# A change to a kernel

A Trainium2 kernel in raw Bass. Each change is traced through the code before it is run; then its result is given, and at the end why.

## The inputs

From the reference program:

~~~python
kernel_name = 'mk_gnn_resnorm_d4_gnn_r16_5b4d64'
~~~

The reference program's inputs, by name, type and shape:

~~~text
x: float32 [3125, 256]
src: int32 [100000]
dst: int32 [100000]
edge_attr_4: float32 [100000, 4]
edge_attr_8: float32 [100000, 8]
edge_weight: float32 [100000]
node_vec: float32 [3125]
L0_gnn_Wq: float32 [256, 256]
L0_gnn_bq: float32 [256]
L0_gnn_Wk: float32 [256, 256]
L0_gnn_bk: float32 [256]
L0_gnn_Wv: float32 [256, 256]
L0_gnn_bv: float32 [256]
L0_gnn_Wt: float32 [2, 8]
L0_gnn_bt: float32 [8]
L0_gnn_Wo: float32 [256, 256]
L0_gnn_bo: float32 [256]
L1_gnn_w1_s: float32 [64, 64]
L1_gnn_w1_v: float32 [64, 64]
L1_gnn_wsc_s: float32 [64, 64]
L1_gnn_wsc_v: float32 [64, 64]
L1_gnn_w2_s: float32 [128, 64]
L1_gnn_w2_v: float32 [128, 64]
L1_gnn_fc_w1: float32 [8, 64]
L1_gnn_fc_w2: float32 [64, 64]
L1_gnn_fc_w3: float32 [64, 256]
L1_gnn_g_s: float32 [64]
L1_gnn_g_v: float32 [64]
L2_gnn_Wq: float32 [256, 256]
L2_gnn_bq: float32 [256]
L2_gnn_Wk: float32 [256, 256]
L2_gnn_bk: float32 [256]
L2_gnn_Wv: float32 [256, 256]
L2_gnn_bv: float32 [256]
L2_gnn_Wo: float32 [256, 256]
L2_gnn_bo: float32 [256]
L3_gnn_W1: float32 [256, 256]
L3_gnn_b1: float32 [256]
L3_gnn_W2: float32 [256, 256]
L3_gnn_b2: float32 [256]
~~~

## The kernel

This version passes the check below. Parts that the changes do not touch are left out, as marked.

~~~python
from contextlib import ExitStack
import numpy as np
import concourse.bass as bass
from concourse import mybir
F32 = mybir.dt.float32
I32 = mybir.dt.int32
BF16 = mybir.dt.bfloat16
ALU = mybir.AluOpType
ACT = mybir.ActivationFunctionType
AX = mybir.AxisListType
P = 128
N_NODES = 3125
N_EDGES = 100000
D = 256
H = 8
DH = D // H
HC = DH + 1
AC = H * HC
MUL = 64
EC = 784
E_PAD = P * EC
NT = (N_NODES + P - 1) // P
LAST = N_NODES - (NT - 1) * P
NB = NT + 1
PAD_KEY = NB * P - 1
Q = 4
ME = Q * P
NM = (E_PAD + NB * (ME - 1)) // ME
U = 4
NM += -NM % U
NMA = NM + 4
NEG = -1.0e30
LN_EPS = 1e-5
CREDIT = U
class Macro:
    def __init__(self, i, off, before=0, per=U):
        self.i, self.off, self.before, self.per = i, off, before, per
        self.u, self.v = off % per, off % 2
    def done(self, lag=0):
        return self.i * self.per + (self.off + 1 + CREDIT - lag + self.before)
    def turns(self, n, lag=0):
        return self.i * n + ((self.off // self.per + 1 - lag) * n + self.before // self.per * n)
    def index(self):
        return self.i * self.per + self.off
class Chain:
    def __init__(self, engine, sem):
        self.e, self.sem, self.n, self.i, self.per, self.at = engine, sem, 0, 0, 0, 0
    def __call__(self, ins):
        ins.then_inc(self.sem, 1)
        self.n += 1
        return self.n
    def wait(self, n=None):
        self.e.wait_ge(self.sem, self.i * self.per + (self.n if n is None else n))
    def enter(self, i, per):
        self.i, self.per, self.at = i, per, self.n
    def leave(self, times):
        assert self.n - self.at == self.per, (self.n - self.at, self.per)
        self.n = self.at + self.per * times
        self.i = self.per = 0
def top(ap):
    return ap.bitcast(BF16)[..., 1::2]
def bcast(ap, axis, shape):
    return ap.unsqueeze(axis).to_broadcast(shape)
def gnn_kernel(nc, io, out):
    ctx = ExitStack()
    with ctx:
        def sb(name, shape, dt=F32):
            return ctx.enter_context(nc.sbuf_tensor(name, shape, dt))
        def sem(name):
            return ctx.enter_context(nc.semaphore(name))
        def dram(name, shape, dt=F32):
            return nc.dram_tensor(name, shape, dt, kind="Internal").ap()
        WD, WS = 4, 16
# ... lines 74 to 81 left out
        ident = sb("ident", [P, P])
        ones = sb("ones", [P, P])
        tri = sb("tri", [P, P])
        x_sb = sb("x_sb", [P, NB, D])
# ... lines 86 to 99 left out
        ps = ctx.enter_context(nc.psum_tensor("ps", [P, 8, 512], F32))
        sems = {}
        credits = []
        def S(name):
            if name not in sems:
                sems[name] = sem(name)
            return sems[name]
        T = nc.tensor
        V = nc.vector
        A = nc.scalar
        G = nc.gpsimd
        s_bar = sem("s_bar")
        the_vchain = Chain(None, S("c_vector"))
        def vchain(e):
            the_vchain.e = e
            return the_vchain
        bars = [0]
        programs = {k: [] for k in ("sync", "gpsimd", "scalar", "vector", "tensor")}
        def phase(**fns):
            bars[0] += 1
            meet = 5 * bars[0]
            for name, todo in programs.items():
                todo.append((fns.get(name), meet))
        ai = acc_raw[:, :, :].rearrange("p a b -> p (a b)")
        FREE = {"at": 0}
        def scratch(cols, dt=F32, shape=None):
            at = FREE["at"]
            FREE["at"] += cols
            assert FREE["at"] <= NB * (AC + D), FREE["at"]
            v = ai[:, at:at + cols]
            return v if dt == F32 else v.bitcast(dt)
# ... lines 131 to 150 left out
        RH = 8
        jcmp = big[0:1, :]
        def consts_vector(e):
            c = vchain(e)
            c(V.memset(zero, 0.0))
            c(V.memset(x_sb[:, NT - 1:NB, :], 0.0))
            c(V.memset(zero26, 0.0))
            c(V.memset(ones[:, :], 1.0))
            e.wait_ge(S("s_iota"), 4)
            c(V.tensor_scalar(ident[:, :], iota[:, :], pcol[:, 0:1], None, ALU.is_equal))
            c(V.tensor_scalar(tri[:, :], iota[:, :], pcol[:, 0:1], None, ALU.is_gt))
            fill = gat[:, :, :, :].rearrange("p a b c -> p (a b c)")
# ... lines 163 to 173 left out
        FR = NMA
        assert (NMA * ME // P) % FR == 0
        def consts_sync(e):
            x_in = io["x"]
            e.wait_ge(S("c_vector"), 2)
            e.dma_start(x_sb[:, 0:NT - 1, :],
                        x_in[0:(NT - 1) * P, :].rearrange("(j p) d -> p j d", p=P)).then_inc(S("s_x"), 16)
            e.dma_start(x_sb[0:LAST, NT - 1, :], x_in[(NT - 1) * P:N_NODES, :]).then_inc(S("s_x"), 16)
            fill = gat[:, :, :, :].rearrange("p a b c -> p (a b c)")
            n = 0
# ... lines 184 to 191 left out
        def consts_gpsimd(e):
            G.iota(iota[:, :], [[1, P]], base=0, channel_multiplier=0,
                   allow_small_or_imprecise_dtypes=True).then_inc(S("s_iota"), 1)
            G.iota(iota26[:, :], [[1, NB]], base=0, channel_multiplier=0,
                   allow_small_or_imprecise_dtypes=True).then_inc(S("s_iota"), 1)
            G.iota(pcol[:, :], [[1, 1]], base=0, channel_multiplier=1,
                   allow_small_or_imprecise_dtypes=True).then_inc(S("s_iota"), 1)
            G.iota(jcmp[:, 0:NMA], [[1, NMA]], base=0, channel_multiplier=0,
                   allow_small_or_imprecise_dtypes=True).then_inc(S("s_iota"), 1)
        phase(sync=consts_sync, vector=consts_vector, gpsimd=consts_gpsimd)
        def sort(k):
# ... lines 203 to 206 left out
            def load(e):
                e.dma_start(key_i, key_in).then_inc(s_in, 16)
                e.dma_start(idx_i, idx_in).then_inc(s_in, 16)
                if k == "d":
                    e.dma_start(ew, io["edge_weight"]).then_inc(s_in, 16)
            def place(e):
# ... lines 213 to 233 left out
                e.wait_ge(S(f"s_tot_{k}"), 1)
                c(V.tensor_copy(tot, ps[:, 0, 0:NB]))
                c(V.tensor_copy(offs, ps[:, 1, 0:NB]))
                c.wait()
                c(V.tensor_scalar(tot_i, tot, float(ME - 1), None, ALU.add))
# ... lines 239 to 271 left out
            def totals(e):
                e.wait_ge(S(f"s_cnt_{k}"), 1)
                T.matmul(ps[:, 0, 0:NB], ones[:, :], cnt, start=True, stop=True)
                T.matmul(ps[:, 1, 0:NB], tri[:, :], cnt, start=True, stop=True).then_inc(S(f"s_tot_{k}"), 1)
            return load, place, totals
        def write_by_dst():
# ... lines 278 to 286 left out
                def turn(i, at_i):
                    for h in range(2):
                        if at_i is not None:
                            e.wait_ge(slot_of[h], at_i * (16 * RH) + 16 * RH)
                        at = i * (2 * RH) + h * RH
                        for w, col in parts:
                            o = rr[:, h, :, w]
                            if w == 0:
                                o = o.bitcast(I32)
                            A.activation(o, col[:, bass.ds(at, RH)], ACT.Copy).then_inc(S("s_ring_d"), 1)
                        A.activation(pring[:, h * RH:(h + 1) * RH], pos_i[:, bass.ds(at, RH)], ACT.Copy)\
                            .then_inc(S("s_ring_d"), 1)
# ... lines 299 to 325 left out
            def attrs(e, i, g, before=None):
                if before is not None:
                    e.wait_ge(put[g], before)
                    e.sem_inc(S("s_sp"), 1)
                for w0, w1, name in ((2, 6, "edge_attr_4"), (6, 14, "edge_attr_8")):
                    e.dma_start(rr[:, g, :, w0:w1], io[name][:, bass.ds(i, group), :]).then_inc(came[g], 16)
            def fill(e, i, g, before=None):
                if before is not None:
                    e.wait_ge(put[g], before)
                for w in range(2):
                    A.activation(rr[:, g, :, w], by_src[:, w, bass.ds(i, group)], ACT.Copy)\
                        .then_inc(filled[g], 1)
                A.activation(pr[:, g * group:(g + 1) * group], by_src[:, 2, bass.ds(i, group)].bitcast(I32), ACT.Copy)\
                    .then_inc(filled[g], 1)
            def ahead(fn):
                def go(e, i, u):
                    if u >= 2:
                        g = u - 2
                        at = e.snap(i * (2 * group) + (2 + g) * group)
                        fn(e, at, g, i * n + n)
                return go
            def write(e, i, u):
                if u >= 2:
                    return
                e.wait_ge(filled[u], i * 3 + 3)
                e.sem_inc(S("s_gp"), 1)
                e.wait_ge(came[u], i * 32 + 32)
                e.sem_inc(S("s_gp"), 1)
                for t in range(group):
                    e.indirect_dma_start(
                        out=recs["s"], out_offset=bass.IndirectOffsetOnAxis(
                            ap=pr[:, u * group + t:u * group + t + 1], axis=0),
                        in_=rr[:, u, t, :], in_offset=None).then_inc(put[u], 16)
            def written(e):
                for g in range(2):
                    e.wait_ge(put[g], n * (NM // U))
                    e.sem_inc(S("s_gp"), 1)
            def first(fn):
                return lambda e: [fn(e, g * group, g) for g in range(2)]
            return dict(sync=(first(attrs), ahead(attrs), lambda e: [e.wait_ge(came[g], 32 * (NM // U + 1)) for g in range(2)]),
                        scalar=(first(fill), ahead(fill), None),
                        gpsimd=(None, write, written))
        oh_wide = gat[0:1, :, :, :].rearrange("p a b c -> p (a b c)")
        load, place, totals = sort("d")
        phase(sync=load, vector=place, tensor=totals)
        fill_ring, scatter = write_by_dst()
        load, place, totals = sort("s")
        phase(sync=load, vector=place, tensor=totals, scalar=fill_ring, gpsimd=scatter)
        work = sb("work", [P, 3072])
        xs = work[:, 0:1024].rearrange("p (u c) -> p u c", u=2)
        xt = work[:, 1024:2048].rearrange("p (u c) -> p u c", u=2)
        stage = work[:, 2048:3072].rearrange("p (u c) -> p u c", u=2)
        def stages(tag, *names, credit=CREDIT):
            made = {}
            for n in names:
                made[n] = sem(f"{tag}_{n}")
                credits.append((made[n], credit))
            return made
        def row_bcast(src):
            return src.partition_broadcast(P)
        tile_sems = stages("tile", "copy", "turn", "xt", "mm", "evac")
        s_w = sem("tile_w")
        s_out = [sem(f"tile_out{u}") for u in range(2)]
        credits += [(one, 1) for one in s_out]
        s_ready = sem("tile_ready")
        rounds = {"all": 0, "out": 0, "loads": 0}
        def project(tag, n_chunks, zin, loads, groups, evac, out_dma=None, prepare=None, prep_ws=None):
            s, before = tile_sems, NB * rounds["all"]
            kept = NB * rounds["out"]
            rounds["all"] += 1
            rounds["out"] += out_dma is not None
            ready = rounds["all"]
            rounds["loads"] += 16 * len(loads)
            loaded = rounds["loads"]
            wide = n_chunks * P
            def load(e):
                for dst_ap, src_ap in loads:
                    e.dma_start(dst_ap, src_ap).then_inc(s_w, 16)
                if out_dma is not None:
                    with e.Fori(0, NB // 2) as i:
                        for u in range(2):
                            m = Macro(i, u, before, 2)
                            at = e.snap(m.index())
# ... lines 409 to 413 left out
            def copies(e):
                e.wait_ge(s_ready, ready)
                with e.Fori(0, NB // 2) as i:
                    for u in range(2):
                        m = Macro(i, u, before, 2)
                        e.wait_ge(s["turn"], m.done(2))
                        G.tensor_copy(xs[:, u, 0:wide], zin[:, bass.ds(m.index(), 1), 0:wide])\
                            .then_inc(s["copy"], 1)
            def tensor(e):
                e.wait_ge(s_w, loaded)
                e.wait_ge(s_ready, ready)
                with e.Fori(0, NB // 2) as i:
                    for u in range(2):
                        m = Macro(i, u, before, 2)
                        e.wait_ge(s["copy"], m.done())
                        e.wait_ge(s["xt"], m.done(2))
                        for c in range(n_chunks):
                            last = T.transpose(ps[:, u, c * P:(c + 1) * P], xs[:, u, c * P:(c + 1) * P],
                                               ident[:, :])
                        last.then_inc(s["turn"], 1)
                        e.wait_ge(s["xt"], m.done())
                        e.wait_ge(s["evac"], m.done(2))
                        for b, c0, c1, terms in groups:
                            for n, (c, w) in enumerate(terms):
                                last = T.matmul(ps[:, 2 + 2 * u + b, c0:c1], xt[:, u, c * P:(c + 1) * P], w,
                                                start=(n == 0), stop=(n == len(terms) - 1))
                        last.then_inc(s["mm"], 1)
            def scalar(e):
                with e.Fori(0, NB // 2) as i:
                    for u in range(2):
                        m = Macro(i, u, before, 2)
                        e.wait_ge(s["turn"], m.done())
                        e.wait_ge(s["mm"], m.done(2))
                        A.activation(xt[:, u, 0:wide], ps[:, u, 0:wide], ACT.Copy).then_inc(s["xt"], 1)
            def vector(e):
                c = vchain(e)
# ... lines 450 to 456 left out
                with e.Fori(0, NB // 2) as i:
                    for u in range(2):
                        m = Macro(i, u, before, 2)
                        e.wait_ge(s["mm"], m.done())
                        if out_dma is not None:
                            e.wait_ge(s_out[u], Macro(i, u, kept, 2).turns(16, 1) + 1)
                        evac(e, m, ps[:, 2 + 2 * u:4 + 2 * u, :], stage[:, u, :]).then_inc(s["evac"], 1)
            phase(sync=load, gpsimd=copies, tensor=tensor, scalar=scalar, vector=vector)
        def store_rows(table, width):
            def go(e, m, src):
                t = table.rearrange("(j p) c -> j p c", p=P)
                return e.dma_start(t[bass.ds(m, 1)].rearrange("a p c -> p (a c)"), src[:, 0:width])
            return go
        junk = acc_raw[:, :, 0:D]
        def rstd(e, c, s_act, n, stat, scale, tmp):
            c(V.tensor_scalar(tmp, stat, scale, LN_EPS, ALU.mult, ALU.add))
            c.wait()
            e.sem_inc(s_act[0], 1)
            e.wait_ge(s_act[1], n)
            c(V.reciprocal(stat, tmp))
            c.wait()
        def layernorm(tag, before=None, after=None, roots=()):
# ... lines 479 to 483 left out
            def vector(e):
                c = vchain(e)
                n = 0
                if before:
                    n = before(e, c, s_act)
                x = x_sb[:, :, :]
                c(V.tensor_reduce(mean, x, AX.X, ALU.add))
                c.wait()
# ... lines 492 to 495 left out
                c(V.tensor_tensor(junk, x, x, ALU.mult))
                c.wait()
                c(V.tensor_reduce(var, junk, AX.X, ALU.add))
                c.wait()
                rstd(e, c, s_act, n + 1, var, 1.0 / D, tmp)
                c(V.tensor_tensor(x, x, bcast(var, 2, [P, NB, D]), ALU.mult))
                c.wait()
                if after:
                    after(e, c)
            def scalar(e):
                for n, t in enumerate(todo):
                    e.wait_ge(s_act[0], n + 1)
                    A.activation(t, t, ACT.Sqrt).then_inc(s_act[1], 1)
            return vector, scalar
        def macro_loops(ahead, first, body, after=None, start=0, side=None):
            def go(e):
                for m in range(ahead):
                    first(e, Macro(0, m))
                if side and side[0]:
                    side[0](e)
                for m in range(start):
                    body(e, lambda lag, m=m: Macro(0, m + lag))
                with e.Fori(0, NM // U) as i:
                    for u in range(U):
                        body(e, lambda lag, i=i, u=u + start: Macro(i, u + lag))
                        if side:
                            side[1](e, i, u)
                if side and side[2]:
                    side[2](e)
                if after:
                    after(e)
            return go
        iota4 = bcast(iota[:, :], 1, [P, Q, P])
        def attention(L, k, table):
            timed = L == 0
            only = ("ln", "mt", "dg", "mb", "td", "tx", "warm") if timed else ("s3", "st", "sp", "me")
            s = stages(f"a{L}", "oh", "tr", "oht", "qx", "prod", "mq", "f", "ef", "p", "pv", "sum", "flush", *only)
            if not timed:
                s_hm, s_hr = sem(f"a{L}_hm"), sem(f"a{L}_hr")
                credits.append((s_hr, 3))
            s_rec = [sem(f"a{L}_rec{u}") for u in range(U)]
            s_gat = [sem(f"a{L}_gat{u}") for u in range(U)]
            s_go = sem(f"a{L}_go")
            cB = sem(f"a{L}_cB")
            AHEAD = 3
            START = 1
            side = write_by_src() if timed else {}
            acc = acc_raw[:, :, 0:AC]
            r_sb = rec[k]
            oht = xs
            prod = big[:, 0:Q * D].rearrange("p (q c) -> p q c", q=Q)
            pvb = big[:, Q * D:Q * D + 2 * Q * AC].rearrange("p (u q c) -> p u q c", u=2, q=Q)
            col = lambda a, n: small[:, a:a + n]
            v4 = lambda a: a.rearrange("p (q h) -> p q h", q=Q)
            td, ab, sg, ln = (col(a, 4) for a in (0, 4, 8, 12))
            sc, t1, t2, sm = (col(a, 32) for a in (32, 64, 96, 128))
            ff = [col(a, 8) for a in (184, 416)]
            mq, mn, dd, mx = (col(a, 8) for a in (160, 168, 176, 192))
            mr = small[0:H, 200:201]
            warm = small[:, 280:281]
            dg = small[0:H, 208:216]
            r1 = col(224, 32)
            s3 = small[:, 288:336].bitcast(BF16)
            st3 = small[:, 336:400].bitcast(BF16)
            nh = [work[:, c:c + 256].bitcast(BF16) for c in (2048, 1024)]
            sel = small[:, 400:416].bitcast(BF16)
            bigI = work[:, 2304:2368].bitcast(BF16)
            identb = work[:, 2368:2432].bitcast(BF16)
            w0, w1, bt4 = rows[:, 0:8], rows[:, 8:16], rows[:, 16:48]
            bank7 = ps[:, 7, :]
            psQ = [ps[:, 1 + 2 * v * timed:3 + 2 * v * timed, :].rearrange("p b c -> p (b c)")
                   for v in range(2)]
            psO = [ps[:, 5 + v if timed else 3, 0:AC] for v in range(2)]
            times = bank7[:, 280:280 + 3 * Q].rearrange("p (q t) -> p q t", t=3)
            tp = rows[:, 64:64 + 3 * NB // 2].bitcast(BF16).rearrange("p (j t) -> p j t", t=3)
            tps = small[:, 256:268].rearrange("p (q t) -> p q t", t=3)
            turned = ps[:, 0, 0:Q * P // 2].bitcast(BF16)
            q_lag, o_lag = (2, 2) if timed else (1, 1)
            r = recs[k].rearrange("(m p q) w -> m p (q w)", p=P, q=Q)
            def sync_a(e, m):
                at = e.snap(m.index())
                e.wait_ge(s["mq" if timed else "prod"], m.done(U))
                e.sem_inc(S("s_sp"), 1)
                e.dma_start(r_sb[:, m.u, :, :].rearrange("p q w -> p (q w)"),
                            r[bass.ds(at, 1)].rearrange("a p c -> p (a c)")).then_inc(s_rec[m.u], 16)
            def sync(e):
                if timed:
                    wt = io["L0_gnn_Wt"]
                    e.dma_start(w0, row_bcast(wt[0])).then_inc(S("s_wt"), 16)
                    e.dma_start(w1, row_bcast(wt[1])).then_inc(S("s_wt"), 16)
                    for q in range(Q):
                        e.dma_start(bt4[:, q * H:(q + 1) * H], row_bcast(io["L0_gnn_bt"])).then_inc(S("s_wt"), 16)
                    e.dma_start(deg[:, :], io["node_vec"]).then_inc(S("s_wt"), 16)
                if timed:
                    e.wait_ge(s_go, 1)
                macro_loops(AHEAD, sync_a, lambda e, M: sync_a(e, M(AHEAD)), start=START, side=side.get("sync"))(e)
            def pool_a(e, m):
                e.wait_ge(s_rec[m.u], m.turns(16))
                e.sem_inc(S("s_gp"), 1)
                e.wait_ge(s["pv"], m.done(U))
                e.sem_inc(S("s_gp"), 1)
                for q in range(Q):
                    e.indirect_dma_start(
                        out=gat[:, m.u, q, :], out_offset=None, in_=table,
                        in_offset=bass.IndirectOffsetOnAxis(ap=r_sb[:, m.u, q, 0:1].bitcast(I32), axis=0),
                    ).then_inc(s_gat[m.u], 16)
            def pool(e):
                side_work = side.get("gpsimd")
                if timed:
                    macro_loops(AHEAD, pool_a, lambda e, M: pool_a(e, M(AHEAD)), start=START, side=side_work)(e)
                else:
                    def turn(e, M):
                        pool_a(e, M(AHEAD))
                        e.wait_ge(s_gat[M(0).u], M(0).turns(64))
                        weight_values(e, M(0), G)
                    macro_loops(AHEAD, pool_a, turn, start=START)(e)
            def transposes(e, m):
                e.wait_ge(s["oh"], m.done())
                e.wait_ge(s["oht"], m.done(1))
                for q in range(Q):
                    last = T.transpose(turned[:, q * P:(q + 1) * P], top(oh[:, m.u, q, :]), identb)
                last.then_inc(s["tr"], 1)
            def queries(e, m, some=range(Q), j=None):
                j = bucket(e, m) if j is None else j
                if some[0] == 0:
                    e.wait_ge(s["oht"], m.done())
                    e.wait_ge(s["prod"], m.done(q_lag))
                for q in some:
                    o = top(oht[:, m.v, q * P:(q + 1) * P])
                    to = psQ[m.v][:, q * D:(q + 1) * D]
                    T.matmul(to, o, qp[:, bass.ds(j, 1), 0:D], start=True, stop=False)
                    T.matmul(to, o, qp[:, bass.ds(j, 1), D:2 * D], start=False, stop=False)
                    last = T.matmul(to, o, top(qz[:, bass.ds(j, 1), :]), start=False, stop=True)
                if some[-1] == Q - 1:
                    last.then_inc(s["qx"], 1)
            def node_times(e, m):
                j = bucket(e, m)
                e.wait_ge(s["oht"], m.done())
                e.wait_ge(s["td"], m.done(1))
                e.wait_ge(s["f"], m.done(2))
                for q in range(Q):
                    last = T.matmul(times[:, q, :], top(oht[:, m.v, q * P:(q + 1) * P]), tp[:, bass.ds(j, 1), :],
                                    start=True, stop=True)
                last.then_inc(s["tx"], 1)
            def maxima(e, m, z=None, ahead=None):
                if timed:
                    e.wait_ge(s["mq"], m.done())
                    T.transpose(bank7[0:H, 16:16 + P], mq, ident[:, :]).then_inc(s["mt"], 1)
                    if z:
                        sums(e, z, range(2))
                    e.wait_ge(s["dg"], m.done())
                    T.matmul(bank7[:, 144:144 + H], ones[0:H, :], dg, start=True, stop=True).then_inc(s["mb"], 1)
                else:
                    j = bucket(e, ahead)
                    e.wait_ge(s["s3"], m.done())
                    T.transpose(bank7[0:96, 192:256].bitcast(BF16), s3, identb).then_inc(s["st"], 1)
                    e.wait_ge(s["sp"], m.done())
                    for h in range(H):
                        e.wait_ge(s_hr, m.i * (U * H) + (m.off * H + h + 1))
                        node_scores(h, 4 + h % 3, m.v)
                        if h % 2:
                            queries(e, ahead, range(h // 2, h // 2 + 1), j)
                    e.wait_ge(s["mq"], m.done())
                    for q in range(Q):
                        last = T.matmul(bank7[:, 152 + q * H:160 + q * H], oht[:, m.v, q * P:(q + 1) * P], mn,
                                        start=True, stop=True)
                    last.then_inc(s["me"], 1)
            def sums(e, m, some=range(Q)):
                if some[0] == 0:
                    e.wait_ge(s["p"], m.done())
                    e.wait_ge(s["pv"], m.done())
                    e.wait_ge(s["flush"], m.done(o_lag))
                for q in some:
                    last = T.matmul(psO[m.v], oh[:, m.u, q, :], pvb[:, m.v, q, :], start=(q == 0), stop=(q == Q - 1))
                if some[-1] == Q - 1:
                    last.then_inc(s["sum"], 1)
            def node_scores(h, b, v):
                for q in range(Q):
                    c = q * H + h
                    T.matmul(ps[:, b, q * P:(q + 1) * P], sel[0:96, c:c + 1].to_broadcast([96, P]),
                             st3[0:96, :], start=(q == 0), stop=False)
                T.matmul(ps[:, b, :], bigI, nh[v], start=False, stop=True).then_inc(s_hm, 1)
            def tensor(e):
                e.wait_ge(s_go, 1)
                transposes(e, Macro(0, 0))
                if timed:
                    node_times(e, Macro(0, 0))
                queries(e, Macro(0, 0))
                transposes(e, Macro(0, 1))
                if timed:
                    node_times(e, Macro(0, 1))
                if timed:
                    queries(e, Macro(0, 1))
                    maxima(e, Macro(0, 0))
                    transposes(e, Macro(0, 2))
                    node_times(e, Macro(0, 2))
                    queries(e, Macro(0, 2))
                else:
                    maxima(e, Macro(0, 0), ahead=Macro(0, 1))
                    transposes(e, Macro(0, 2))
                def turn(e, M):
                    if timed:
                        maxima(e, M(1), M(0))
                        sums(e, M(0), range(2, 3))
                        transposes(e, M(3))
                        sums(e, M(0), range(3, Q))
                        node_times(e, M(3))
                        queries(e, M(3))
                    else:
                        maxima(e, M(1), ahead=M(2))
                        transposes(e, M(3))
                        sums(e, M(0))
                macro_loops(0, None, turn, start=START)(e)
            def evac(e, m):
                e.wait_ge(s["tr"], m.done())
                e.wait_ge(s["qx"] if timed else s["me"], m.done(2))
                if not timed:
                    A.activation(nh[m.v], turned, ACT.Identity, scale=-1.0, bias=1.0)
                A.activation(oht[:, m.v, :], turned, ACT.Copy).then_inc(s["oht"], 1)
            def log_times(e, m):
                e.wait_ge(s["td"], m.done())
                A.activation(ln, ab, ACT.Ln, scale=1.0 / 3600.0, bias=1.0).then_inc(s["ln"], 1)
            def preload(e, m):
                e.wait_ge(s["warm"], m.done(1))
                A.activation(warm, ones[:, 0:1], ACT.Exp).then_inc(s["warm"], 1)
            def act(e, m):
                if not timed:
                    e.wait_ge(s["st"], m.done())
                    A.activation(st3[0:96, :], bank7[0:96, 192:256].bitcast(BF16), ACT.Copy).then_inc(s["sp"], 1)
                e.wait_ge(s["f"], m.done())
                e.wait_ge(s["sum"], m.done(2))
                A.activation(pvb[:, m.v, :, :].rearrange("p q (h c) -> p q h c", c=HC)[:, :, :, DH],
                             v4(sm), ACT.Exp).then_inc(s["p"], 1)
                A.activation(ff[m.v], dd, ACT.Exp).then_inc(s["ef"], 1)
# ... lines 730 to 742 left out
                def turn(e, M):
                    if timed:
                        preload(e, M(1))
                        evac(e, M(3))
                        act(e, M(1))
                        log_times(e, M(2))
                    else:
                        act(e, M(1))
                        evac(e, M(3))
                macro_loops(0, None, turn, start=START, side=side.get("scalar"))(e)
            def one_hot(e, m, q):
                if q == 0:
                    e.wait_ge(s_rec[m.u], m.turns(16))
                    e.wait_ge(s["sum"], m.done(U))
                ins = V.tensor_scalar(oh[:, m.u, q, :], iota[:, :], r_sb[:, m.u, q, 1:2], None, ALU.is_equal)
                if q == Q - 1:
                    ins.then_inc(s["oh"], 1)
            def bucket(e, m):
                return e.value_load(jmap[k][0:1, bass.ds(m.index(), 1)], min_val=0, max_val=NB - 1)
# ... lines 762 to 784 left out
            def score_timed(c, e, a, z, nxt, b, y):
# ... lines 786 to 788 left out
                if z:
                    weight_values(e, z)
                e.wait_ge(s["prod"], a.done())
                k_sc = c(V.tensor_reduce(sc, prod.rearrange("p q (h c) -> p (q h) c", c=DH), AX.X, ALU.add))
                more = times_1(c, e, b)
                next(more)
# ... lines 795 to 809 left out
                e.wait_ge(s["mt"], a.done())
                k_mr = c(V.tensor_reduce(mr, bank7[0:H, 16:16 + P], AX.X, ALU.max))
                next(more)
                one_hot(e, nxt, 1)
                c.wait(k_mr)
                V.tensor_scalar(dg, ident[0:H, 0:H], mr, None, ALU.mult).then_inc(s["dg"], 1)
                next(more)
                one_hot(e, nxt, 2)
                next(more)
                mj = m_run[:, bass.ds(ja, 1), :]
                e.wait_ge(s["mb"], a.done())
                k_mn = c(V.tensor_tensor(mn, mj, bank7[:, 144:144 + H], ALU.max))
                one_hot(e, nxt, 3)
                c.wait(k_mn)
# ... lines 824 to 829 left out
            def score_plain(c, e, a, _z, nxt, _b, y):
                e.wait_ge(s["qx"], a.done())
                multiply(e, a)
                jy = bucket(e, y) if y else None
                e.wait_ge(s["prod"], a.done())
                k_sc = c(V.tensor_reduce(sc, prod.rearrange("p q (h c) -> p (q h) c", c=DH), AX.X, ALU.add))
                one_hot(e, nxt, 0)
                c.wait(k_sc)
# ... lines 838 to 850 left out
                for h in range(H):
                    e.wait_ge(s_hm, a.i * (U * H) + (a.off * H + h + 1))
                    V.tensor_reduce(mx[:, h:h + 1], ps[:, 4 + h % 3, :], AX.X, ALU.max)\
                        .then_inc(s_hr, 1)
                mj = m_run[:, bass.ds(ja, 1), :]
# ... lines 856 to 861 left out
                e.wait_ge(s["me"], a.done())
                c(V.tensor_tensor(v4(sm), v4(sc), v4(bank7[:, 152:184]), ALU.subtract))
                c.wait(k_dd)
                V.tensor_scalar(mj, mn, 1.0, None, ALU.mult).then_inc(s["f"], 1)
            def multiply(e, m):
                e.wait_ge(s_gat[m.u], m.turns(64))
                V.tensor_tensor(prod, psQ[m.v].rearrange("p (q c) -> p q c", q=Q), gat[:, m.u, :, 0:D],
                                ALU.mult).then_inc(s["prod"], 1)
            def weight_values(e, m, engine=V):
                e.wait_ge(s["p"], m.done())
                pw = pvb[:, m.v, :, :].rearrange("p q (h c) -> p q h c", c=HC)
                gv = gat[:, m.u, :, D:2 * D].rearrange("p q (h c) -> p q h c", c=DH)
                engine.tensor_tensor(pw[:, :, :, 0:DH], gv, pw[:, :, :, DH:HC].to_broadcast([P, Q, H, DH]),
                                ALU.mult).then_inc(s["pv"], 1)
            def rescale(c, e, m, j):
                aj = acc[:, bass.ds(j, 1), :].rearrange("p a (h c) -> p (a h) c", c=HC)
                e.wait_ge(s["ef"], m.done())
                e.wait_ge(s["flush"], m.done(1))
                return c(V.tensor_tensor(aj, aj, bcast(ff[m.v], 2, [P, H, HC]), ALU.mult))
            def add_sums(c, e, m, j, k_fl):
                aj = acc[:, bass.ds(j, 1), :].rearrange("p a (h c) -> p (a h) c", c=HC)
                c.wait(k_fl)
                e.wait_ge(s["sum"], m.done())
                V.tensor_tensor(aj, aj, psO[m.v].rearrange("p (h c) -> p h c", c=HC), ALU.add).then_inc(s["flush"], 1)
            def dve(e):
                c = vchain(e)
                c(V.memset(acc, 0.0))
                c(V.memset(m_run[:, :, :], NEG))
                c(V.tensor_copy(identb, ident[:, :]))
                if not timed:
                    c(V.tensor_scalar(qz[:, :, :], qz[:, :, :], DH ** -0.5, None, ALU.mult))
# ... lines 893 to 928 left out
                def turn(e, M):
                    c = Chain(e, cB)
                    z = M(START)
                    c.n = first + (z.off - START) * per
                    c.enter(z.i, U * per)
                    score(c, e, M(1 + START), z, M(AHEAD + START), M(2 + START), M(START - 1))
                    assert c.n - c.at == per, (L, c.n - c.at)
# ... lines 936 to 939 left out
        def halves(w):
            return w.rearrange("(c p) n -> p c n", p=P)
        def qkv(tag, L, table):
            loads = []
            for n, x in enumerate("qkv"):
                loads.append((wk[:, :, n * D:(n + 1) * D], halves(io[f"L{L}_gnn_W{x}"])))
                loads.append((rows[:, n * D:(n + 1) * D], row_bcast(io[f"L{L}_gnn_b{x}"])))
            groups = [(0, 0, D, [(c, wk[:, c, 0:D]) for c in range(2)]),
                      (1, 0, 2 * D, [(c, wk[:, c, D:3 * D]) for c in range(2)])]
            def evac(e, m, pp, st):
                V.tensor_tensor(qz[:, bass.ds(m.index(), 1), :], pp[:, 0, 0:D], rows[:, 0:D], ALU.add)
                return V.tensor_tensor(st, pp[:, 1, :], rows[:, D:3 * D], ALU.add)
            project(tag, 2, x_sb, loads, groups, evac, store_rows(table, 2 * D))
        def add_to_x(e, m, pp, st):
            xj = x_sb[:, bass.ds(m.index(), 1), :]
            return V.tensor_tensor(xj, xj, pp[:, 0, 0:D], ALU.add)
        def out_proj(tag, L, prepare=None):
            def prep(e, c):
                if prepare:
                    prepare(e, c)
            def bias(e, c):
                c(V.tensor_tensor(x_sb[:, :, :], x_sb[:, :, :], bcast(rows[:, 0:D], 1, [P, NB, D]), ALU.add))
            loads = [(wk[:, :, 0:D], halves(io[f"L{L}_gnn_Wo"])), (rows[:, 0:D], row_bcast(io[f"L{L}_gnn_bo"]))]
            project(tag, 2, qz, loads, [(0, 0, D, [(c, wk[:, c, 0:D]) for c in range(2)])], add_to_x,
                    prepare=prep, prep_ws=bias)
        acc4 = acc_raw[:, :, 0:AC].rearrange("p j (h c) -> p j h c", c=HC)
        qz4 = qz[:, :, :].rearrange("p j (h c) -> p j h c", c=DH)
        def softmax_over_edges():
            gmax = small[:, 0:H]
            F = big[:, 0:NT * H]
# ... lines 970 to 992 left out
            def scalar(e):
                e.wait_ge(S("n0_f"), 1)
                A.activation(F, F, ACT.Exp).then_inc(S("n0_e"), 1)
            def tensor(e):
                e.wait_ge(S("n0_f"), 2)
                T.matmul(ps[:, 7, 0:H], ones[:, :], part, start=True, stop=True).then_inc(S("n0_z"), 1)
            phase(vector=vector, scalar=scalar, tensor=tensor)
        qkv("p0", 0, kv0)
# ... lines 1001 to 1007 left out
        def layer1():
            wy = wts[:, 0:2 * 2 * P].rearrange("p (c n) -> p c n", c=2)
            def w_blocks(c, sel_):
                return wy[:, c, sel_ * P:(sel_ + 1) * P]
# ... lines 1012 to 1020 left out
            def split(e, c):
                c(V.tensor_copy(qz[:, :, 0:MUL], x_sb[:, :, 0:MUL]))
                for d in range(3):
                    c(V.tensor_copy(qz[:, :, (d + 1) * MUL:(d + 2) * MUL], x_sb[:, :, MUL + d::3]))
                c.wait()
            def evac(e, m, pp, st):
                V.tensor_scalar(qz[:, bass.ds(m.index(), 1), :].rearrange("p a (c n) -> p (a c) n", c=2),
                                pp[:, :, P:2 * P], y_scale, None, ALU.mult)
                return V.tensor_scalar(st[:, 0:D].rearrange("p (c n) -> p c n", c=2), pp[:, :, 0:P],
                                       y_scale, None, ALU.mult)
            def clear(e):
                V.memset(wts[:, 0:4 * P], 0.0).then_inc(w_zero, 1)
                e.wait_ge(w_zero, 1)
# ... lines 1034 to 1056 left out
            def sync_a(e, m):
                i = e.snap(m.index())
                e.wait_ge(s["msg"], m.done(U))
                e.sem_inc(S("s_sp"), 1)
                r = recs["s"].rearrange("(m p q) w -> m p (q w)", p=P, q=Q)
                e.dma_start(r_sb[:, m.u, :, :].rearrange("p q w -> p (q w)"),
                            r[bass.ds(i, 1)].rearrange("a p c -> p (a c)")).then_inc(s_rec[m.u], 16)
            def sync(e):
                for dst_ap, name in ((fc1, "fc_w1"), (fc2, "fc_w2"), (fc3, "fc_w3")):
                    e.dma_start(dst_ap, io[f"L1_gnn_{name}"]).then_inc(S("e1_fc"), 16)
                macro_loops(3, sync_a, lambda e, M: sync_a(e, M(3)))(e)
            def pool_a(e, m):
                e.wait_ge(s_rec[m.u], m.turns(16))
                e.sem_inc(S("s_gp"), 1)
                e.wait_ge(s["msg"], m.done(U))
                e.sem_inc(S("s_gp"), 1)
                for q in range(Q):
                    e.indirect_dma_start(
                        out=rows_y[m.u][:, q, :], out_offset=None, in_=y1,
                        in_offset=bass.IndirectOffsetOnAxis(ap=r_sb[:, m.u, q, 0:1].bitcast(I32), axis=0),
                    ).then_inc(s_gat[m.u], 16)
            def transposes(e, m):
                e.wait_ge(s_rec[m.u], m.turns(16))
                e.wait_ge(s["g2"], m.done(1))
                for q in range(Q):
                    last = T.transpose(ps[0:8, 0, q * P:(q + 1) * P], r_sb[:, m.u, q, 6:14], ident[:, :])
                last.then_inc(s["tr"], 1)
            def layer_1(e, m):
                e.wait_ge(s["at"], m.done())
                e.wait_ge(s["g1"], m.done(1))
                T.matmul(ps[0:64, 1, :], fc1, at, start=True, stop=True).then_inc(s["h1"], 1)
            def layer_2(e, m):
                e.wait_ge(s["g1"], m.done())
                e.wait_ge(s["g2"], m.done(1))
                e.sem_inc(S("s_pe"), 1)
                T.matmul(ps[0:64, 0, :], fc2, h1, start=True, stop=True).then_inc(s["h2"], 1)
            def layer_3(e, m):
                e.wait_ge(s["g2"], m.done())
                e.wait_ge(s["wr"], m.done(1))
                for q in range(Q):
                    last = T.matmul(psW[:, q].rearrange("p k n -> p (k n)"), h2[:, q * P:(q + 1) * P], fc3,
                                    start=True, stop=True)
                last.then_inc(s["w"], 1)
            def sums(e, m, q):
                if q == 0:
                    e.wait_ge(s["oh"], m.done())
                    e.wait_ge(s["msg"], m.done())
                    e.wait_ge(s["flush"], m.done(2))
                T.matmul(psDeg[m.v], top(oh[:, m.u, q, :]), top(ones[:, 0:1]), start=(q == 0), stop=(q == Q - 1))
                ins = T.matmul(ps[:, 5 + m.v, :], oh[:, m.u, q, :],
                               msg[m.v][:, q].rearrange("p c h n -> p (c h n)"),
                               start=(q == 0), stop=(q == Q - 1))
                if q == Q - 1:
                    ins.then_inc(s["sum"], 1)
            def tensor(e):
                e.wait_ge(S("e1_fc"), 48)
                e.wait_ge(S("e1_go"), 1)
                for m in range(2):
                    for part in (transposes, layer_1, layer_2, layer_3):
                        part(e, Macro(0, m))
                def turn(e, M):
                    transposes(e, M(2))
                    sums(e, M(0), 0)
                    layer_1(e, M(2))
                    sums(e, M(0), 1)
                    layer_2(e, M(2))
                    sums(e, M(0), 2)
                    sums(e, M(0), 3)
                    layer_3(e, M(2))
                macro_loops(0, None, turn)(e)
            def act(e, m):
                e.wait_ge(s["tr"], m.done())
                e.wait_ge(s["h1"], m.done(1))
                A.activation(at, ps[0:8, 0, :], ACT.Copy).then_inc(s["at"], 1)
                e.wait_ge(s["h1"], m.done())
                e.wait_ge(s["h2"], m.done(1))
                A.activation(h1, ps[0:64, 1, :], ACT.Silu, scale=8.0 ** -0.5).then_inc(s["g1"], 1)
                e.wait_ge(s["h2"], m.done())
                e.wait_ge(s["w"], m.done(1))
                A.activation(h2, ps[0:64, 0, :], ACT.Silu, scale=MUL ** -0.5).then_inc(s["g2"], 1)
                e.wait_ge(s["w"], m.done())
                e.wait_ge(s["wr"], m.done(1))
# ... lines 1139 to 1141 left out
            def one_hot(e, m, q):
                if q == 0:
                    e.wait_ge(s_rec[m.u], m.turns(16))
                    e.wait_ge(s["sum"], m.done(U))
                ins = V.tensor_scalar(oh[:, m.u, q, :], iota[:, :], r_sb[:, m.u, q, 1:2], None, ALU.is_equal)
                if q == Q - 1:
                    ins.then_inc(s["oh"], 1)
# ... lines 1149 to 1175 left out
            def add_sums(c, e, m):
                j = e.value_load(jmap["s"][0:1, bass.ds(m.index(), 1)], min_val=0, max_val=NB - 1)
                e.wait_ge(s["flush"], m.done(1))
                e.wait_ge(s["sum"], m.done())
                dj, aj = deg[:, bass.ds(j, 1)], acc[:, bass.ds(j, 1), :]
                V.tensor_tensor(dj, dj, psDeg[m.v], ALU.add)
                V.tensor_tensor(aj, aj, ps[:, 5 + m.v, :], ALU.add).then_inc(s["flush"], 1)
            def dve(e):
                c = vchain(e)
# ... lines 1185 to 1194 left out
                def turn(e, M):
                    c = Chain(e, cB)
                    c.n = per * M(1).off
                    c.enter(M(1).i, U * per)
                    messages(c, e, M(1), M(3))
                    assert c.n - c.at == per
                    add_sums(c, e, M(0))
# ... lines 1202 to 1206 left out
            def scale(e):
                c = vchain(e)
                c(V.tensor_scalar(deg[:, :], deg[:, :], 1.0, None, ALU.max))
                c.wait()
                e.sem_inc(s_act[0], 1)
                e.wait_ge(s_act[1], 1)
                c(V.reciprocal(small[:, 0:NB], deg[:, :]))
                c.wait()
                c(V.tensor_tensor(acc, acc, bcast(small[:, 0:NB], 2, [P, NB, 2 * D]), ALU.mult))
                c.wait()
            def root(e):
                e.wait_ge(s_act[0], 1)
                A.activation(deg[:, :], deg[:, :], ACT.Sqrt).then_inc(s_act[1], 1)
            phase(vector=scale, scalar=root)
            out_scale = (2 * MUL) ** -0.5 * MUL ** -0.5
            def w_adjust(e, c):
                c(V.tensor_scalar(w2[MUL:P, 0, :], w2[MUL:P, 0, :], INV_SQRT3, None, ALU.mult))
            def evac2(e, m, pp, st):
                t = qz[:, bass.ds(m.index(), 1), :]
                return V.scalar_tensor_tensor(t, pp[:, 0, 0:D], out_scale, t, ALU.mult, ALU.add)
# ... lines 1227 to 1231 left out
            def rms(e, c, s_act):
# ... lines 1233 to 1251 left out
                c.wait()
                xs_ = x_sb[:, :, 0:MUL]
                c(V.tensor_tensor(xs_, xs_, zs, ALU.add))
                for d in range(3):
                    xd = x_sb[:, :, MUL + d::3]
                    c(V.tensor_tensor(xd, xd, qz[:, :, (d + 1) * MUL:(d + 2) * MUL], ALU.add))
                c.wait()
# ... lines 1259 to 1262 left out
        def softmax_by_node(e, c):
            den = acc4[:, :, :, DH]
            c(V.tensor_scalar(den, den, 1e-30, None, ALU.max))
            c.wait()
            c(V.reciprocal(big[:, 0:NB * H].rearrange("p (j h) -> p j h", h=H), den))
            c.wait()
            rden = big[:, 0:NB * H].rearrange("p (j h) -> p j h", h=H)
            for h in range(H):
                c(V.tensor_tensor(qz4[:, :, h, :], acc4[:, :, h, 0:DH], bcast(rden[:, :, h], 2, [P, NB, DH]),
                                  ALU.mult))
            c.wait()
        def layer2():
            qkv("p2", 2, kv2)
            attention(2, "s", kv2)
            out_proj("o2", 2, prepare=softmax_by_node)
            v, a = layernorm("l2")
            phase(vector=v, scalar=a)
        def layer3():
# ... lines 1281 to 1284 left out
            acc = acc_raw[:, :, 0:D]
            r = recs["d"].rearrange("(m p q) w -> m p (q w)", p=P, q=Q)
            def sync_a(e, m):
                i = e.snap(m.index())
                e.wait_ge(s["sum"], m.done(U))
                e.sem_inc(S("s_sp"), 1)
                e.dma_start(r_sb[:, m.u, :, :].rearrange("p q w -> p (q w)"),
                            r[bass.ds(i, 1)].rearrange("a p c -> p (a c)")).then_inc(s_rec[m.u], 16)
            def sync(e):
                e.dma_start(x3.rearrange("(j p) c -> p j c", p=P), x_sb[:, :, :]).then_inc(S("e3_x"), 16)
                e.wait_ge(S("e3_x"), 16)
                macro_loops(3, sync_a, lambda e, M: sync_a(e, M(3)))(e)
            def pool_a(e, m):
                e.wait_ge(s_rec[m.u], m.turns(16))
                e.sem_inc(S("s_gp"), 1)
                e.wait_ge(s["sum"], m.done(U))
                e.sem_inc(S("s_gp"), 1)
                for q in range(Q):
                    e.indirect_dma_start(
                        out=gat[:, m.u, q, 0:D], out_offset=None, in_=x3,
                        in_offset=bass.IndirectOffsetOnAxis(ap=r_sb[:, m.u, q, 0:1].bitcast(I32), axis=0),
                    ).then_inc(s_gat[m.u], 16)
            def pool(e):
                e.wait_ge(S("e3_x"), 16)
                macro_loops(3, pool_a, lambda e, M: pool_a(e, M(3)))(e)
            def pe(e, m):
                e.wait_ge(s["oh"], m.done())
                e.wait_ge(s_gat[m.u], m.turns(64))
                e.wait_ge(s["flush"], m.done(2))
                for q in range(Q):
                    last = T.matmul(ps[:, 5 + m.v, 0:D], oh[:, m.u, q, :], gat[:, m.u, q, 0:D],
                                    start=(q == 0), stop=(q == Q - 1))
                last.then_inc(s["sum"], 1)
            def tensor(e):
                macro_loops(0, None, lambda e, M: pe(e, M(0)))(e)
            def dve_a(e, m):
                e.wait_ge(s_rec[m.u], m.turns(16))
                e.wait_ge(s["sum"], m.done(U))
                for q in range(Q):
                    last = V.tensor_scalar(oh[:, m.u, q, :], iota[:, :], r_sb[:, m.u, q, 1:2],
                                           r_sb[:, m.u, q, 2:3], ALU.is_equal, ALU.mult)
                last.then_inc(s["oh"], 1)
            def dve_b(e, m):
                j = e.value_load(jmap["d"][0:1, bass.ds(m.index(), 1)], min_val=0, max_val=NB - 1)
                e.wait_ge(s["flush"], m.done(1))
                e.wait_ge(s["sum"], m.done())
                aj = acc[:, bass.ds(j, 1), :]
                V.tensor_tensor(aj, aj, ps[:, 5 + m.v, 0:D], ALU.add).then_inc(s["flush"], 1)
            def dve(e):
                V.memset(acc, 0.0).then_inc(S("e3_z"), 1)
                e.wait_ge(S("e3_z"), 1)
                macro_loops(3, dve_a, lambda e, M: (dve_a(e, M(3)), dve_b(e, M(0))))(e)
            phase(sync=sync, gpsimd=pool, tensor=tensor, vector=dve)
            wide = acc_raw[:, :, 0:2 * D]
            w4 = wts[:, 0:4 * D].rearrange("p (c n) -> p c n", c=4)
            def inputs_(e, c):
                nb = wide[:, :, 0:D]
                c(V.tensor_tensor(qz[:, :, :], nb, x_sb[:, :, :], ALU.mult))
                c(V.tensor_copy(wide[:, :, D:2 * D], x_sb[:, :, :]))
                c.wait()
                c(V.tensor_tensor(nb, nb, qz[:, :, :], ALU.add))
                c.wait()
            def bias(e, c):
                c(V.tensor_tensor(rows[:, 0:D], rows[:, 0:D], rows[:, D:2 * D], ALU.add))
            def evac(e, m, pp, st):
                return V.tensor_tensor(qz[:, bass.ds(m.index(), 1), :], pp[:, 0, 0:D], rows[:, 0:D], ALU.add)
            project("o3", 4, wide, [(w4[:, 0:2, :], halves(io["L3_gnn_W2"])), (w4[:, 2:4, :], halves(io["L3_gnn_W1"])),
# ... lines 1352 to 1354 left out
            def normalize(e, c, s_act):
# ... lines 1356 to 1370 left out
                c.wait()
                c(V.tensor_tensor(x_sb[:, :, :], x_sb[:, :, :], z, ALU.add))
                c.wait()
                return 1
            v, a = layernorm("l3", before=normalize, roots=[small[:, 128:128 + NB]])
            phase(vector=v, scalar=a)
            def store(e):
                e.dma_start(out[0:(NT - 1) * P, :].rearrange("(j p) d -> p j d", p=P), x_sb[:, 0:NT - 1, :])\
                    .then_inc(S("s_out"), 16)
                e.dma_start(out[(NT - 1) * P:N_NODES, :], x_sb[0:LAST, NT - 1, :]).then_inc(S("s_out"), 16)
                e.wait_ge(S("s_out"), 32)
            phase(sync=store)
# ... lines 1383 to 1385 left out
        def run(e, todo):
            for fn, meet in todo:
                if fn:
                    fn(e)
                e.drain().then_inc(s_bar, 1)
                e.wait_ge(s_bar, meet)
        @block.sync
        def _(e):
            for counter, start in credits:
                e.sem_inc(counter, start)
            run(e, programs["sync"])
        @block.gpsimd
        def _(e):
            run(e, programs["gpsimd"])
        @block.scalar
        def _(e):
            run(e, programs["scalar"])
        @block.vector
        def _(e):
            run(e, programs["vector"])
        @block.tensor
        def _(e):
            run(e, programs["tensor"])
def layout(inputs):
    def pad(a, fill):
        a = np.asarray(a)
        out = np.full((E_PAD,) + a.shape[1:], fill, a.dtype)
        out[:N_EDGES] = a
        return out.reshape((P, EC) + a.shape[1:])
    src, dst = inputs["src"], inputs["dst"]
    more = EC // (NM // U)
# ... lines 1417 to 1431 left out
def kernel(**inputs):
    import concourse.bacc as bacc
    from concourse.bass_utils import run_bass_kernel_spmd
    nc = bacc.Bacc("TRN2", target_bir_lowering=False, num_devices=1)
    arrays = {f"in_{name}": a for name, a in layout(inputs).items()}
    io = {name[3:]: nc.dram_tensor(name, a.shape, mybir.dt.from_np(a.dtype), kind="ExternalInput").ap()
          for name, a in arrays.items()}
    out = nc.dram_tensor("out", (N_NODES, D), F32, kind="ExternalOutput").ap()
    gnn_kernel(nc, io, out)
    return run_bass_kernel_spmd(nc, [arrays], core_ids=[0]).results[0]["out"]
~~~

## The check

Each version is built for the chip and then run in the instruction-level simulator with its race detector on. The run must end, and the outputs must be finite and agree with the reference within bounds. A version can fail by a data race, a semaphore race, a deadlock, NaN or inf, wrong values, a read of memory that it has not written, or a refusal by the build. The simulator fills memory that was never written with NaN and refuses most reads of bytes that still belong to an earlier tile.

## Change 1, to the kernel above

~~~diff
--- before.py
+++ after.py
@@ -372,6 +372,7 @@
         load, place, totals = sort("s")
         phase(sync=load, vector=place, tensor=totals, scalar=fill_ring, gpsimd=scatter)
         work = sb("work", [P, 3072])
+        fill_rows = x_sb[:, 0:2, :].rearrange("p a b -> p (a b)")
         xs = work[:, 0:1024].rearrange("p (u c) -> p u c", u=2)
         xt = work[:, 1024:2048].rearrange("p (u c) -> p u c", u=2)
         stage = work[:, 2048:3072].rearrange("p (u c) -> p u c", u=2)
@@ -526,6 +527,9 @@
                     after(e)
             return go
         iota4 = bcast(iota[:, :], 1, [P, Q, P])
+        def keep_busy(to, n):
+            for _ in range(n):
+                T.matmul(to, top(ident[:, :]), top(fill_rows[:, 0:to.shape[-1]]), start=True, stop=True)
         def attention(L, k, table):
             timed = L == 0
             only = ("ln", "mt", "dg", "mb", "td", "tx", "warm") if timed else ("s3", "st", "sp", "me")
@@ -639,10 +643,13 @@
                 last.then_inc(s["tx"], 1)
             def maxima(e, m, z=None, ahead=None):
                 if timed:
+                    e.wait_ge(s["prod"], m.done())
+                    keep_busy(psQ[m.v][:, 0:512], 8)
                     e.wait_ge(s["mq"], m.done())
                     T.transpose(bank7[0:H, 16:16 + P], mq, ident[:, :]).then_inc(s["mt"], 1)
                     if z:
                         sums(e, z, range(2))
+                    keep_busy(psQ[m.v][:, 0:512], 2)
                     e.wait_ge(s["dg"], m.done())
                     T.matmul(bank7[:, 144:144 + H], ones[0:H, :], dg, start=True, stop=True).then_inc(s["mb"], 1)
                 else:
@@ -1315,6 +1322,7 @@
                     last = T.matmul(ps[:, 5 + m.v, 0:D], oh[:, m.u, q, :], gat[:, m.u, q, 0:D],
                                     start=(q == 0), stop=(q == Q - 1))
                 last.then_inc(s["sum"], 1)
+                keep_busy(ps[:, 0, :], 10)
             def tensor(e):
                 macro_loops(0, None, lambda e, M: pe(e, M(0)))(e)
             def dve_a(e, m):
~~~

### Trace

1. Hunks in order.
- `fill_rows`: a view of `x_sb[:, 0:2, :]`, 2 x 256 = 512 fp32 columns per partition.
- `keep_busy(to, n)`: n TensorE matmuls; stationary `top(ident)`, moving `top(fill_rows[:, 0:w])`, each with start and stop.
- `maxima`, timed branch: a new wait on `s["prod"]`, 8 matmuls into `psQ[m.v][:, 0:512]`, and 2 more before the `dg` wait.
- layer3 `pe`: 10 matmuls into `ps[:, 0, :]` after the `sum` increment.

2. Operands. `ident` is [128,128] fp32; bitcast gives 256 bf16, and `1::2` leaves 128 columns. The moving view is 512 fp32, 1024 bf16, leaving 512. Output is 512 fp32 = 2048 bytes, which the Trainium skill (PSUM page) gives as one bank. With timed = 1, `psQ[v]` is `ps[:, 1+2v:3+2v]`: banks 1,2 or 3,4, so columns 0:512 are bank 1 or bank 3 whole. Both inputs are bf16 in SBUF, starting at partition 0 and offset by 2 bytes, element-aligned. `top(oh)` and `top(qz)` already feed matmuls in this form. No new allocation is made.

3. Are `x_sb` and `ident` written before the reads? `consts_sync` loads `x_sb[:, 0:NT-1, :]` and adds to `s_x`; the lines waiting on `s_x` are not all printed. `project("p0", ...)` consumes `x_sb` in an earlier phase, behind `s_ready`, and each phase ends with drain and `s_bar`. Columns 0:2 lie within 0:24, loaded on all 128 partitions. `ident` is written in `consts_vector`. Any finite bf16 half is good enough, since the product is scrap.

4. Who writes `x_sb` while TensorE reads it? Printed writers are `bias`, `add_to_x`, `layernorm`, `rms` and `normalize`, in phases other than attention 0 and the layer3 gather loop. In the layer3 phase `sync` only reads `x_sb` into `x3`; `dve` writes `acc`, which is `acc_raw`. Two reads of `x_sb` do not conflict. Part of attention's `dve` is left out; none of its printed lines touches `x_sb`.

5. Can the new wait hang? Macro 0 waits `prod >= 0+0+1+4 = 5`: four credits plus `multiply(0)`. That multiply needs `qx(0)`, whose queries TensorE issues before `maxima(0)`. In the first turn of the Fori, start = 1 makes `M(0)` offset 1, so `maxima(M(1))` is macro 2; `queries(2)` went out in the prologue. The peeled turn runs macro 1, also queried there. Midway, at i = 10, u = 0, `maxima` handles macro 42, queried two turns earlier as `M(3)` of 39. The last turn keeps the same spacing. On VectorE, `score_timed` waits `prod` before computing `sc`, and only afterwards waits `mt`; so `prod(m)` does not depend on anything TensorE issues after the new wait. The `mq` increment is unprinted, but the wait right after it was already there.

6. Does the scrap overwrite queries still to be read? The `prod` increment is attached to `multiply`, the VectorE reader of `psQ[m.v]`, so the value 5 for macro 0 says that read is finished. `queries(m+1)` may be pending in the other pair: for m = 2, v = 0, bank 1 is scrapped while macro 3 sits in banks 3,4. No overlap there.

7. Does later work see scrap? `queries(M(3))` writes macro m+2 into the same pair, after both bursts on TensorE, with `start=True` first on each column range. The skill says matmuls complete in program order and `first_mm` overwrites. `multiply(m+2)` waits `qx(m+2)`. VectorE and the queries therefore cannot meet the scrap.

8. Second burst: it stands between `sums(z, range(2))`, which leaves a group open in `psO` (bank 5 or 6), and the `dg` wait. A bit clear in bank 1 or 3 covers only that bank, so the open group keeps its bits. Banks 0 (`turned`) and 7 are untouched by it as well.

9. Layer3: `pe` uses banks 5 and 6, and `dve_b` reads those. Bank 0 has no printed reader in that phase. The `sum` increment remains on the fourth real matmul. At phase end TensorE drains before `project("o3")` writes bank 0.

10. Semaphores: no increment is added; `prod` keeps its credits and VectorE's `multiply`, and the threshold is monotone, so a second waiter alters nothing.

11. Weighing: no fault stands. The riskiest access is the first burst into `psQ[m.v]` against VectorE's read, closed by `e.wait_ge(s["prod"], m.done())`. What remains is in unprinted lines of `score_timed`, `times_1` and `dve`. A pass is forecast.

Verdict before the run: it passes the check (chance of passing: 92 in 100).

### Result

The version passed the check. It also gave the right result on a Trainium2 chip.

## Why change 1 passed

A near version failed with a data race:

~~~text
PsumBankConflict: PSUM bank conflict (core 0): PE WRITE(ps) and the earlier DVE READ(ps) both use PSUM bank 7, partitions 0-31, and nothing orders them: the earlier instruction is DVE instruction #444 and engine PE is only synchronized with DVE instructions through #438.
Prior Instruction I-2561 : DVE TensorReduce wait:S[a0_tx]>=6 out=[dt.float32@small_set+256:[[640, 128], [3, 4]]] in=[dt.float32@ps_set+3864:[[4096, 128], [3, 4], [1, 3]]] op=AluOpType.add axis=AxisListType.X  update:S[a0_cB]++1
[cut]
~~~

From that version to this one:

~~~diff
--- before.py
+++ after.py
@@ -644,10 +644,11 @@
             def maxima(e, m, z=None, ahead=None):
                 if timed:
-                    keep_busy(bank7[:, 300:512], 20)
+                    e.wait_ge(s["prod"], m.done())
+                    keep_busy(psQ[m.v][:, 0:512], 8)
                     e.wait_ge(s["mq"], m.done())
                     T.transpose(bank7[0:H, 16:16 + P], mq, ident[:, :]).then_inc(s["mt"], 1)
                     if z:
                         sums(e, z, range(2))
-                    keep_busy(bank7[:, 300:512], 4)
+                    keep_busy(psQ[m.v][:, 0:512], 2)
                     e.wait_ge(s["dg"], m.done())
                     T.matmul(bank7[:, 144:144 + H], ones[0:H, :], dg, start=True, stop=True).then_inc(s["mb"], 1)
~~~

The easiest place to break was the first burst, because VectorE reads the same PSUM region. With `timed` set, `psQ[m.v][:, 0:512]` is bank 1 or bank 3 whole. Its printed VectorE reader is `multiply(m)`, which increments `s["prod"]` on the reading instruction itself. `e.wait_ge(s["prod"], m.done())` therefore holds TensorE until that read is complete; for macro 0 the value is 5. The next writer of that pair, `queries(M(3))`, follows both bursts on TensorE and begins with `start=True`.

The near version wrote `bank7[:, 300:512]` ahead of the `mq` wait, with no wait in front. The message's VectorE read starts at element 3864 = 7 x 512 + 280, the start of `times`. It covers 12 columns, 280 to 291, so no byte overlaps; the bank is what is shared. PE was synchronized only through #438, before #444. Which burst met it is not named; the first is likely. The deciding rule is that two engines must be ordered per bank and quadrant, not per address: the Trainium skill's PSUM page states it, and the message shows the checker applying it to bank 7. In this version the scrap leaves bank 7 entirely.

The trace in hindsight. Step 4's list of printed writers leaves out `consts_vector` and `consts_sync`, which write `x_sb` in an earlier phase. Steps 5 and 7 rest on a `qx` wait before the timed `multiply` that is not printed: `multiply` itself waits only on `s_gat`, and the printed VectorE wait on `qx` is in `score_plain`. Step 6 decided it: the `prod` increment is on the VectorE reader of the scrapped bank. Step 7 covered the later overwrite, and step 8 placed the second burst outside banks 0, 5, 6 and 7. Recounted and correct: threshold 5, macro 42 queried in the turn of 39, and columns 0:2 inside 0:24.

Step 3 left the `s_x` waits unseen, step 4 part of attention's `dve`, and step 5 the `mq` increment; step 11 added `score_timed` and `times_1`. The clean run settles these for the checker, and the correct chip result agrees.

To carry over. When scrap matmuls are added to fill TensorE idle time, list every other engine's reads and writes in the whole target bank, not just the written columns, and find a wait before the burst that proves the last such access complete.
